# A change to a kernel

A Trainium2 kernel in raw Bass. Each change is traced through the code before it is run; then its result is given, and at the end why.

## The inputs

From the reference program:

~~~python
kernel_name = 'mk_decoder_postln_d2_seqx_r4_aec3b8'
~~~

The reference program's inputs, by name, type and shape:

~~~text
x: float32 [32, 128, 256]
ctx_1024: float32 [32, 128, 256]
mask_BxS2_bk0: bool [32, 128]
L0_attn_a_param: float32 [256]
L0_attn_w_in: float32 [8, 32, 32]
L0_attn_b_in: float32 [8, 32]
L0_attn_w_a: float32 [8, 32, 32]
L0_attn_b_a: float32 [8, 32]
L0_xattn_Wq: float32 [256, 256]
L0_xattn_Wk: float32 [256, 256]
L0_xattn_Wv: float32 [256, 256]
L0_ffn_wg: float32 [256, 8]
L0_ffn_w1: float32 [8, 256, 1024]
L0_ffn_b1: float32 [8, 1024]
L0_ffn_w2: float32 [8, 1024, 256]
L0_ffn_b2: float32 [8, 256]
L1_attn_wq: float32 [256, 2, 128]
L1_attn_wk: float32 [256, 2, 128]
L1_attn_wv: float32 [256, 2, 128]
L1_attn_wo: float32 [2, 128, 256]
L1_xattn_Wq: float32 [256, 256]
L1_xattn_bq: float32 [256]
L1_xattn_Wk: float32 [256, 256]
L1_xattn_bk: float32 [256]
L1_xattn_Wv: float32 [256, 256]
L1_xattn_bv: float32 [256]
L1_xattn_Wo: float32 [256, 256]
L1_xattn_bo: float32 [256]
L1_ffn_hasher_w: float32 [32, 256]
L1_ffn_keys: float32 [64, 32]
L1_ffn_values_down: float32 [64, 256, 32]
L1_ffn_values_up: float32 [64, 32, 256]
L1_ffn_scale: float32 [1]
~~~

## The kernel

This version passes the check below. Parts that the changes do not touch are left out, as marked.

~~~python
from contextlib import ExitStack
import numpy as np
import concourse.bass as bass
from concourse import mybir
F32 = mybir.dt.float32
BF16 = mybir.dt.bfloat16
F32R = mybir.dt.float32r
I32 = mybir.dt.int32
U8 = mybir.dt.uint8
ALU = mybir.AluOpType
ACT = mybir.ActivationFunctionType
AX = mybir.AxisListType.X
P = 128
B, S, D = 32, 128, 256
NC_ = D // P
UB = 2
T = UB * S
UNITS = B // UB
# ... lines 19 to 22 left out
SLOTS = E0 * CAP
# ... lines 24 to 29 left out
def constants():
# ... lines 31 to 48 left out
    first = (np.arange(NC_ * T) % S) == 0
# ... lines 50 to 73 left out
    at, parts, where = 0, [], {}
# ... lines 75 to 79 left out
class Arena:
    def __init__(self, nc, start, tile, size):
        self.nc, self.start, self.tile, self.size, self.at = nc, start, tile, size, 0
    def reset(self, at=0):
        self.at = at
    def take(self, shape, rounded=None):
        n = int(np.prod(shape[1:]))
        if rounded:
            self.at = -(-self.at // 8) * 8
        assert self.at + n <= self.size, (self.at + n, self.size)
        self.at += n
        if rounded:
            return self.view(rounded, self.at - n, shape)
        return self.shaped(self.tile[:, self.at - n:self.at], shape)
# ... lines 94 to 104 left out
class Unit:
    def __init__(self, i, c, m=2):
        self.i, self.c, self.m = i, c, m
        self.fixed = isinstance(i, int)
    @property
    def n(self):
        return self.c if self.fixed else self.i * self.m + self.c
    def div(self, k):
        return self.c // k if self.fixed else self.i * (self.m // k) + self.c // k
    @property
    def p(self):
        return self.c % 2
    def back(self, k):
        return Unit(self.i, self.c - k, self.m)
    def at(self, k, count):
        u = self.back(k)
        return u if not u.fixed or 0 <= u.n < count else None
# ... lines 122 to 131 left out
def done(eng, sem, u, per=1):
    if u.fixed and u.n < 0:
        return
    eng.wait_ge(sem, (u.n + 1) * per)
def landed(eng, sems, u, per=1):
    if u.fixed and u.n < 0:
        return
    eng.wait_ge(sems[u.p], (u.div(2) + 1) * (16 * per))
def landed4(eng, sems, u, per=1):
    if u.fixed and u.n < 0:
        return
    eng.wait_ge(sems[u.c % 4], (u.div(4) + 1) * (16 * per))
def decoder(nc, a, where, out):
    ctx = ExitStack()
    with ctx:
# ... lines 147 to 149 left out
        def sem(name):
            in_use.append(nc.alloc_semaphore(name))
            return in_use[-1]
        def sem2(name):
            return [sem(name + "_0"), sem(name + "_1")]
        psum = ctx.enter_context(nc.psum_tensor("psum", [P, 8, 512], F32))
        def bank(k):
            return psum[:, k, :]
        def units(ap):
            return ap.rearrange("(u b) s d -> u s b d", b=UB)
        NB = SLOTS // P
        cF_d = nc.dram_tensor("cF_d", [UNITS, P, NC_ * T], F32, kind="Internal").ap()
# ... lines 162 to 164 left out
        kv_d = nc.dram_tensor("kv_d", [UNITS, P, 2, NC_ * T], F32, kind="Internal").ap()
# ... lines 166 to 173 left out
        def table(name):
            at, n = where[name]
            return const[:, at:at + n]
# ... lines 177 to 199 left out
        arena_x = Arena(nc, -(-nc.sbuf_base // 32) * 32, sb("arena_x", [P, ARENA_X]), ARENA_X)
# ... lines 201 to 221 left out
        at = 0
# ... lines 223 to 246 left out
        for b in range(UB):
            late.append((bv2_b[:, b * D:(b + 1) * D],
                         a["L1_xattn_bv"].rearrange("(a n) -> a n", a=1).broadcast_to([P, D])))
        late.append((bo_b[:, :], a["L1_xattn_bo"].rearrange("(a n) -> a n", a=1).broadcast_to([P, D])))
        late.append((b2_b[:, :, :], a["L0_ffn_b2"].rearrange("(a e) n -> a e n", a=1).broadcast_to([P, E0, D])))
        late.append((scale_b[:, :], a["L1_ffn_scale"].rearrange("(a n) -> a n", a=1).broadcast_to([P, 1])))
# ... lines 253 to 255 left out
        def add(engine, part):
            phases[engine].append(part)
        def run_layer():
            with nc.Block() as block:
                @block.sync
                def _(eng):
                    for part in phases["sync"]:
                        part(eng)
                @block.tensor
                def _(eng):
                    for part in phases["tensor"]:
                        part(eng)
                @block.scalar
                def _(eng):
                    for part in phases["scalar"]:
                        part(eng)
                @block.vector
                def _(eng):
                    for part in phases["vector"]:
                        part(eng)
                @block.gpsimd
                def _(eng):
                    for part in phases["gpsimd"]:
                        part(eng)
# ... lines 280 to 302 left out
        def setup_tensor(pe):
# ... lines 304 to 307 left out
            nc.tensor.transpose(bank(6)[:, 0:B], mask_f[:, :], ident[0:B, 0:B]).then_inc(s_maskT, 1)
        def setup_vector(dve):
            dve.wait_ge(s_const, 16 * N_EARLY)
            nc.vector.tensor_scalar(mask_f[:, :], mask_in[:, :], -BIG, None, ALU.mult).then_inc(s_maskf, 1)
            dve.wait_ge(s_maskT, 1)
            nc.vector.tensor_copy(mask_key[:, :], bank(6)[:, 0:B]).then_inc(s_mask, 1)
# ... lines 314 to 316 left out
            nc.vector.tensor_scalar(hgate_b[:, :], vec[:, V_BIN:V_BIN + 4], 0.5, None, ALU.mult).then_inc(s_setup, 1)
            nc.vector.tensor_scalar(kb_par[:, 0, :], vec[:, V_BK:V_BK + 2], table("even_heads"), None,
                                    ALU.mult).then_inc(s_setup, 1)
            nc.vector.tensor_scalar(kb_par[:, 1, :], vec[:, V_BK:V_BK + 2], table("odd_heads"), None,
                                    ALU.mult).then_inc(s_setup, 1)
# ... lines 322 to 324 left out
            nc.vector.tensor_copy(causal_bf[:, :], table("causal")).then_inc(s_setup, 1)
# ... lines 326 to 330 left out
            nc.vector.tensor_scalar(pdecay[:, :], ndecay[:, :], 0.5, None, ALU.mult).then_inc(s_setup, 1)
            dve.wait_ge(s_setup, 9)
            nc.vector.tensor_scalar(ndecay[:, :], ndecay[:, :], -0.5, None, ALU.mult).then_inc(s_setup, 1)
# ... lines 334 to 357 left out
        def ln_apply(dve, u, src, dst, stats, sems):
            s_st, s_ag, s_rs, s_out = sems
            done(dve, s_rs, u)
            for b in range(UB):
                ins = nc.vector.tensor_scalar(dst[:, b, :], src[:, b, :], stats[:, b, 6:7], stats[:, b, 8:9],
                                              ALU.subtract, ALU.mult)
# ... lines 364 to 374 left out
        def project_features(dst, name, src):
            for m in range(NC_):
                for c in range(NC_):
                    ins = nc.tensor.matmul(dst[:, m * T:(m + 1) * T], w[name][:, c, m * P:(m + 1) * P],
                                           src[:, c, :], start=(c == 0), stop=(c == NC_ - 1))
            return ins
        def project_rows(dst, name, src):
            for b in range(UB):
                for c in range(NC_):
                    ins = nc.tensor.matmul(dst[:, b * D:(b + 1) * D], src[:, c, b * S:(b + 1) * S],
                                           w[name][:, c, :], start=(c == 0), stop=(c == NC_ - 1))
            return ins
# ... lines 387 to 415 left out
        arena_y.reset(12800)
# ... lines 417 to 420 left out
        a_in, a_inc, a_cst = sem2("a_in"), sem2("a_inc"), sem2("a_cst")
# ... lines 422 to 432 left out
        a_st = sem2("a_st")
        A_LAG = 6
        def a_sync(sp):
            def step(t):
# ... lines 437 to 443 left out
                if u4:
                    done(sp, a_cF, u4)
                    sp.dma_start(cF_d[u4.n], A["cF"][:, u4.p].rearrange("p c t -> p (c t)")).then_inc(a_cst[u4.p], 16)
# ... lines 447 to 449 left out
                if t.fixed and t.n == 2:
                    for dst, src in late:
                        sp.dma_start(dst, src).then_inc(s_late, 16)
                if t.fixed and t.n == UNITS:
                    m_weights(sp, Unit(0, 0))
                    m_weights(sp, Unit(0, 2))
                if t.fixed and t.n == UNITS + 1:
                    for k in range(2):
                        landed(sp, a_cst, Unit(0, 2 + k))
                    for k in range(4):
                        kv_load(sp, Unit(0, k, 4))
            pipelined(sp, UNITS, A_LAG, step)
        def a_tensor(pe):
# ... lines 463 to 471 left out
            def step(t):
# ... lines 473 to 541 left out
                if u3:
                    landed(pe, a_inc, u3)
# ... lines 544 to 546 left out
                if u0:
                    landed(pe, a_in, u0)
                    done(pe, a_thx, u0.back(1))
                    to_feature(bank(2), A["x"][:, u0.p]).then_inc(aT_x, 1)
                if t.fixed and t.n == UNITS + A_LAG - 2:
# ... lines 552 to 554 left out
                    kv_project(pe, Unit(0, 0, 4))
            pipelined(pe, UNITS, A_LAG, step)
        def a_scalar(act):
            act.wait_ge(s_setup, N_SETUP)
            act.wait_ge(a_init, 2)
            def step(t):
# ... lines 561 to 592 left out
                if u6:
                    done(act, aT_x2, u6)
                    done(act, a_logit, u6.back(2))
                    nc.scalar.activation(A["x2F"][:, u6.p], chunks(bank(0)), ACT.Copy).then_inc(a_x2F, 1)
                if u3:
                    done(act, aT_x1, u3)
                    done(act, a_q, u3.back(2))
                    nc.scalar.activation(A["x1F"][:, u3.p], chunks(bank(1)), ACT.Copy).then_inc(a_x1F, 1)
                if u6:
                    done(act, a_logit, u6)
                    nc.scalar.activation(logits[:, bass.ds(u6.n * UB, UB), :],
                                         bank(7)[:, 256:256 + UB * E0].rearrange("p (b e) -> p b e", e=E0),
                                         ACT.Copy).then_inc(a_lg, 1)
                if u4:
                    done(act, a_v, u4)
                    done(act, a_ret, u4.back(2))
                    nc.scalar.activation(A["v"][:, u4.p], seqs(bank(6)), ACT.Copy).then_inc(a_vs, 1)
                if u3:
                    done(act, aT_c, u3)
                    done(act, a_v, u3.back(2))
                    landed(act, a_cst, u3.back(2))
                    nc.scalar.activation(A["cF"][:, u3.p], chunks(bank(3)), ACT.Copy).then_inc(a_cF, 1)
                if u0:
                    done(act, aT_x, u0)
                    done(act, a_r1, u0.back(2))
                    nc.scalar.activation(A["xF"][:, u0.p], chunks(bank(2)), ACT.Copy).then_inc(a_xF, 1)
            pipelined(act, UNITS, A_LAG, step)
        def a_vector(dve):
            def bc(name, n):
                return table(name)[:, None, :].broadcast_to([P, n, S])
            def xpos(src, cos, sin, t1, t2, s_t):
                q = src.rearrange("p (c b s) -> p c b s", c=NC_, b=UB)
                nc.vector.tensor_tensor(t1.rearrange("p c (b s) -> p (c b) s", b=UB),
                                        src.rearrange("p (n s) -> p n s", s=S), bc(cos, NC_ * UB),
                                        ALU.mult).then_inc(s_t, 1)
                turn = table(sin).rearrange("p (c s) -> p c s", c=NC_)[:, :, None, :]
                nc.vector.tensor_tensor(t2.rearrange("p c (b s) -> p c b s", b=UB), q,
                                        turn.broadcast_to([P, NC_, UB, S]), ALU.mult).then_inc(s_t, 1)
            def step(t):
# ... lines 632 to 635 left out
                if u2:
                    p = u2.p
                    flat = {n: A[n][:, p].rearrange("p c t -> p (c t)") for n in ("inv", "h")}
                    flat |= {n: A[n].rearrange("p c t -> p (c t)") for n in ("u", "r")}
                    done(dve, a_thx, u2)
                    done(dve, a_mg, u2.back(2))
                    nc.vector.scalar_tensor_tensor(A["g"][:, p], A["thx"][:, p], 1.0, A["xF"][:, p], ALU.add,
                                                   ALU.mult).then_inc(a_g1, 1)
                    done(dve, a_cap, u2)
                    nc.vector.tensor_tensor_scan(flat["u"], flat["inv"], table("cap"), 1.0, ALU.mult,
# ... lines 646 to 650 left out
                if u5:
                    done(dve, a_score, u5)
                    done(dve, a_ret, u5.back(2))
                    nc.vector.tensor_tensor(A["sc"][:, u5.p], bank(7)[:, 0:UB * S].rearrange("p (b s) -> p b s", b=UB),
                                            bc("decay_t", UB), ALU.mult).then_inc(a_sc, 1)
# ... lines 656 to 659 left out
                if u2:
                    done(dve, a_xe, u2)
                    done(dve, a_r, u2)
                    nc.vector.tensor_tensor_scan(flat["h"], flat["r"], flat["h"], 0.0, ALU.mult,
# ... lines 664 to 686 left out
                if u5:
                    done(dve, aT_x2, u5.back(2))
                    landed(dve, a_st, u5.back(2))
# ... lines 690 to 695 left out
        def a_gpsimd(pool):
            def step(t):
# ... lines 698 to 700 left out
                if u2:
# ... lines 702 to 704 left out
                    nc.gpsimd.tensor_tensor(A["h"][:, u2.p], A["m"][:, u2.p], A["g"][:, u2.p],
                                            ALU.mult).then_inc(a_mg, 1)
                    done(pool, a_mg, u2)
                    nc.gpsimd.tensor_tensor(A["h"][:, u2.p], A["h"][:, u2.p],
                                            table("scan_eps")[:, :, None].broadcast_to([P, NC_, T]),
# ... lines 710 to 734 left out
        KB = TOP0 * B
        R = {}
        arena_x.reset()
        R["lane_oh"] = arena_x.take([P, KB, P])
        R["block_id"] = arena_x.take([P, KB, NB + 1])
        KV = {"kv": arena_x.take([P, 4, 2, NC_ * T])}
        for n in ("eq", "rk", "l2"):
            R[n] = arena_x.take([P, B, E0])
        R["oh"] = arena_x.take([P, TOP0, B, E0])
# ... lines 744 to 747 left out
        for n in ("m1", "m2", "mr", "ex"):
            R[n] = arena_x.take([P, B])
        for n in ("posk", "basek", "valid", "slot", "slot2", "lane"):
            R[n] = arena_x.take([P, TOP0, B])
        R["lane_i"] = arena_x.take([P, KB]).bitcast(I32).rearrange("p (c b) -> p c b", c=TOP0)
        R["sums"] = arena_x.take([P, NB + 1])
        arena_y.reset(10240)
        KV["cF"] = arena_y.take([P, 4, NC_, T])
        r_v = sem("r_v")
        r_ex, r_rank, r_oh, r_sums, r_rows = sem("r_ex"), sem("r_rank"), sem("r_oh"), sem("r_sums"), sem("r_rows")
        R_PARTS = 4
        RV_ONEHOT, RV_GAP = 11, 12
        per_parity = UNITS // 2
        def r_vector(dve):
            k = [0]
            def then(ins):
                k[0] += 1
                ins.then_inc(r_v, 1)
                dve.wait_ge(r_v, k[0])
            def over_e(ap, n=B):
                return ap[:, :, None].broadcast_to([P, n, E0])
            def first_max(src, m, oh):
                then(nc.vector.tensor_reduce(m, src, AX, ALU.max))
                then(nc.vector.tensor_tensor(R["eq"], src, over_e(m), ALU.is_equal))
                then(nc.vector.tensor_tensor(R["rk"], R["eq"], table("rank")[:, None, :].broadcast_to([P, B, E0]),
                                             ALU.mult))
                then(nc.vector.tensor_reduce(R["mr"], R["rk"], AX, ALU.max))
                then(nc.vector.tensor_tensor(oh, R["rk"], over_e(R["mr"]), ALU.is_equal))
# ... lines 776 to 778 left out
            then(nc.vector.scalar_tensor_tensor(R["l2"], R["oh"][:, 0], -BIG, logits[:, :, :], ALU.mult, ALU.add))
            first_max(R["l2"], R["m2"], R["oh"][:, 1])
            then(nc.vector.tensor_tensor(R["m2"], R["m2"], R["m1"], ALU.subtract))
            assert k[0] == RV_GAP
            dve.wait_ge(r_ex, 1)
            then(nc.vector.tensor_scalar(R["m1"], R["ex"], 1.0, None, ALU.add))
            then(nc.vector.reciprocal(gates[:, 0, :], R["m1"]))
            then(nc.vector.tensor_tensor(gates[:, 1, :], gates[:, 0, :], R["ex"], ALU.mult))
            dve.wait_ge(r_rank, 1)
            then(nc.vector.tensor_copy(R["tot"], bank(1).rearrange("p (k e) -> p e k", e=E0)))
            tot, inc = (R[n].rearrange("p e k -> p (e k)") for n in ("tot", "inc"))
            then(nc.vector.tensor_tensor_scan(inc, table("keep_seg"), tot, 0.0, ALU.mult, ALU.add))
            then(nc.vector.tensor_tensor(tot, inc, tot, ALU.subtract))
            then(nc.vector.tensor_tensor(R["pos"], bank(0).rearrange("p (k e) -> p k e", e=E0),
                                         R["tot"].rearrange("p e k -> p k e"), ALU.add))
            oh = R["oh"].rearrange("p c b e -> p (c b) e")
            flat = {n: R[n].rearrange("p c b -> p (c b)") for n in ("posk", "basek", "valid", "slot", "slot2", "lane")}
            then(nc.vector.tensor_tensor(R["sel"], R["pos"], oh, ALU.mult))
            then(nc.vector.tensor_reduce(flat["posk"], R["sel"], AX, ALU.add))
            then(nc.vector.tensor_tensor(R["sel"], oh, table("base")[:, None, :].broadcast_to([P, KB, E0]), ALU.mult))
            then(nc.vector.tensor_reduce(flat["basek"], R["sel"], AX, ALU.add))
            then(nc.vector.tensor_scalar(flat["valid"], flat["posk"], float(CAP), None, ALU.is_lt))
            then(nc.vector.tensor_tensor(gates[:, :, :], gates[:, :, :], R["valid"], ALU.mult))
            then(nc.vector.tensor_tensor(flat["slot"], flat["posk"], flat["valid"], ALU.mult))
            then(nc.vector.tensor_tensor(flat["slot"], flat["slot"], flat["basek"], ALU.add))
            then(nc.vector.tensor_copy(slot_g[:, :, :], R["slot"]))
            then(nc.vector.tensor_scalar(flat["slot2"], flat["valid"], -4.0 * SLOTS, 4.0 * SLOTS, ALU.mult, ALU.add))
            then(nc.vector.tensor_tensor(flat["slot2"], flat["slot2"], flat["slot"], ALU.add))
            then(nc.vector.tensor_scalar(R["lane_i"], slot_g[:, :, :], P - 1, None, ALU.bitwise_and))
            then(nc.vector.tensor_copy(R["lane"], R["lane_i"]))
            n = KB // R_PARTS
            for part in range(R_PARTS):
                at = slice(part * n, (part + 1) * n)
# ... lines 812 to 821 stand in the diff
                                    ALU.subtract).then_inc(r_rows, 1)
        def r_scalar(act):
            act.wait_ge(r_v, RV_GAP)
            nc.scalar.activation(R["ex"], R["m2"], ACT.Exp).then_inc(r_ex, 1)
        def r_ranks(pe):
            pe.wait_ge(r_v, RV_ONEHOT)
            oh = R["oh"].rearrange("p c b e -> p (c b e)")
            nc.tensor.matmul(bank(0), table("before"), oh, start=True, stop=True)
            nc.tensor.matmul(bank(1), table("ones"), oh, start=True, stop=True).then_inc(r_rank, 1)
        def r_slot_rows(pe, part):
            pe.wait_ge(r_oh, 2 * (part + 1))
            n = KB // R_PARTS
            for k in range(part * n, (part + 1) * n):
                ins = nc.tensor.matmul(bank(6)[:, 0:NB + 1], R["lane_oh"][:, k, :], R["block_id"][:, k, :],
                                       start=(k == 0), stop=(k == KB - 1))
            if part == R_PARTS - 1:
# ... lines 838 to 843 stand in the diff
        def kv_project(pe, u):
            landed4(pe, kv_in, u)
            done(pe, kv_s, u.back(2), 2)
            project_features(bank(2 + 2 * u.p), "L1_xattn_Wk", KV["cF"][:, u.c % 4])
            project_rows(bank(3 + 2 * u.p), "L1_xattn_Wv", KV["cF"][:, u.c % 4]).then_inc(kv_p, 1)
        def kv_tensor(pe):
# ... lines 850 to 868 stand in the diff
            for k in range(2):
# ... lines 870 to 882 stand in the diff
        add("scalar", kv_scalar)
        add("tensor", kv_tensor)
        add("sync", r_sync)
        MT = 512
        MS = MT // P
# ... lines 888 to 890 left out
        arena_y.reset()
        arena_x.reset()
# ... lines 893 to 904 left out
        m_w, m_b1 = sem2("m_w"), sem("m_b1")
        m_in, m_T, m_xh, m_xF = sem2("m_in"), sem("m_T"), sem("m_xh"), sem("m_xF")
        m_hp, m_hs, m_hh, m_hl, m_yp, m_y = (sem("m_" + n) for n in ("hp", "hs", "hh", "hl", "yp", "y"))
        m_wa, m_wb, m_ws = sem("m_wa"), sem("m_wb"), sem("m_ws")
        m_st = sem2("m_st")
# ... lines 910 to 917 left out
        def m_gpsimd(pool):
# ... lines 919 to 921 left out
            for n in range(TILES):
                u = Unit(0, n)
# ... lines 924 to 930 left out
        def m_sync(sp):
            def step(t):
                v = t.back(-2)
                if t.c % 2 == 0 and not (t.fixed and not 2 <= t.n < TILES - 2):
                    done(sp, m_yp, t.back(1))
                    m_weights(sp, v)
                u = t.at(2, TILES)
                if u:
                    done(sp, m_y, u, 2)
# ... lines 940 to 951 stand in the diff
                    w2 = [x.rearrange("p (c d) -> p c d", c=HC) for x in (M["w_high"][:, wb, 1], M["w2_low"][:, wb])]
                    pe.wait_ge(m_ws, (u.div(2) + 1) * 2 * PIECES)
                    done(pe, m_xF, u, 2)
                    for m in range(HC):
                        if m >= 4:
# ... lines 957 to 964 left out
                if u0:
                    landed(pe, m_in, u0, MS)
# ... lines 967 to 982 left out
        def m_scalar(act):
            def step(t):
# ... lines 985 to 1001 left out
                if u0:
                    done(act, m_T, u0)
                    done(act, m_hp, u0.back(2), HC)
                    for c in range(NC_):
                        nc.scalar.activation(M["xF"][:, u0.p, 0, c, :], bank(c), ACT.Copy).then_inc(m_xh, 1)
            pipelined(act, TILES, 1, step, unroll=4, peel=4)
        def m_vector(dve):
            def split_piece(v, which, k):
# ... lines 1010 to 1012 left out
                if not (v.fixed and n == 0):
# ... lines 1014 to 1019 left out
            def step(t):
                u = t.at(1, TILES)
                if u:
                    v = u.back(-2)
                    more = not (v.fixed and v.n >= TILES)
# ... lines 1025 to 1044 left out
                if u:
                    done(dve, m_yp, u)
                    landed(dve, m_st, u.back(2))
                    for k in range(2):
                        nc.vector.tensor_tensor(M["y"][:, u.p, 2 * k:2 * k + 2, :], seqs(bank(6 + k)),
                                                b2_b[:, bass.ds(u.div(2), 1), :].broadcast_to([P, 2, D]),
                                                ALU.add).then_inc(m_y, 1)
            dve.wait_ge(m_w[0], 32)
            for which in range(2):
                for k in range(PIECES):
                    split_piece(Unit(0, 0), which, k)
# ... lines 1056 to 1066 left out
        arena_y.reset()
# ... lines 1068 to 1087 left out
        c_in, c_y, c_st = sem2("c_in"), sem2("c_y"), sem2("c_st")
        c_idx, c_mix, c_x3T, c_q, c_k, c_v, c_S, c_pT, c_o, c_wo = (
            sem("c_" + n) for n in ("idx", "mix", "x3T", "q", "k", "v", "S", "pT", "o", "wo"))
        c_x3F, c_q2, c_k2, c_vs, c_ex, c_pTs, c_os = (
            sem("c_" + n) for n in ("x3F", "q2", "k2", "vs", "ex", "pTs", "os"))
        c_qt, c_qr, c_kt, c_kr, c_mx, c_sub, c_sum, c_p = (
            sem("c_" + n) for n in ("qt", "qr", "kt", "kr", "mx", "sub", "sum", "p"))
        ln3 = [sem("ln3_" + n) for n in ("st", "ag", "rs", "out")]
# ... lines 1096 to 1103 stand in the diff
                    sp.dma_start(C["x2"][:, u.p], x2_u[u.n]).then_inc(c_in[u.p], 16)
                u = t.at(5, UNITS)
                if u:
                    done(sp, c_x4, u)
                    sp.dma_start(x4_u[u.n], C["x4"][:, u.p]).then_inc(c_st[u.p], 16)
                if t.fixed and t.n == 0:
# ... lines 1110 to 1115 stand in the diff
        def ln_shift(dve, u, stats, sems):
            done(dve, sems[0], u, 2)
            done(dve, sems[2], u.back(1), 2)
            nc.vector.tensor_scalar(stats[:, :, 9:10], stats[:, :, 7:8], LN_EPS, None, ALU.add)
            nc.vector.tensor_scalar(stats[:, :, 10:11], stats[:, :, 6:7], -1.0, None, ALU.mult).then_inc(sems[1], 1)
        def root_and_shift(pool, u, stats, sems):
# ... lines 1122 to 1125 left out
            nc.gpsimd.tensor_tensor(stats[:, :, 11:12], stats[:, :, 10:11], stats[:, :, 8:9],
                                    ALU.mult).then_inc(sems[2], 1)
# ... lines 1128 to 1133 left out
        def c_gpsimd(pool):
# ... lines 1135 to 1137 left out
            def step(t):
# ... lines 1139 to 1141 left out
                if u:
                    landed(pool, c_y, u.back(2), 4)
# ... lines 1144 to 1155 left out
                    root_and_shift(pool, u0, C_st3, ln3)
                if u1:
                    rope_sum(u1, C["q"][:, u1.p], C["t2q"], c_qt, c_qr)
                    rope_sum(u1, C["k"], C["t2k"], c_kt, c_kr)
            pipelined(pool, UNITS, C_LAG, step, unroll=4)
# ... lines 1161 to 1166 stand in the diff
                for h in range(H1):
                    for c in range(NC_):
                        ins = nc.tensor.matmul(bank(k)[:, h * T:(h + 1) * T], w[name][:, c, h * P:(h + 1) * P],
                                               C["x3F"][:, c, :], start=(c == 0), stop=(c == NC_ - 1))
                ins.then_inc(s_out, 1)
            def step(t):
# ... lines 1173 to 1186 left out
                if u2:
# ... lines 1188 to 1192 left out
                    nc.tensor.matmul(bank(4), ident_bf[:, :],
                                     causal_bf[:, None, :].broadcast_to([P, UB * H1, S]), start=True, stop=False,
# ... lines 1195 to 1222 left out
                if u3:
# ... lines 1224 to 1226 left out
                        nc.tensor.matmul(bank(7)[:, b * D:(b + 1) * D], ident, C["x3"][:, u3.c % 4, b, :],
                                         start=True, stop=False)
                        for h in range(H1):
                            ins = nc.tensor.matmul(bank(7)[:, b * D:(b + 1) * D], C["oF"][:, h, b * S:(b + 1) * S],
                                                   w["L1_attn_wo"][:, h, :], start=False, stop=(h == H1 - 1))
# ... lines 1232 to 1237 stand in the diff
                    done(act, c_x3T, u1)
                    done(act, c_v, u1.back(1))
                    nc.scalar.activation(C["x3F"], chunks(bank(0)), ACT.Copy).then_inc(c_x3F, 1)
                if u3:
                    done(act, c_pT, u3)
                    done(act, c_o, u3.back(1))
                    nc.scalar.activation(C["pT"], heads(bank(5)), ACT.Copy).then_inc(c_pTs, 1)
                if u4:
                    landed(act, c_st, u4.back(2))
                    ln_result(act, u4, seqs(bank(7)), C["x4"][:, u4.p], C_st4, ln4)
                if u1:
                    done(act, c_qt, u1)
                    done(act, c_S, u1.back(2))
                    nc.scalar.activation(C["q"][64:P, u1.p], bank(1)[64:P, :].rearrange("p (h t) -> p h t", h=H1),
                                         ACT.Copy).then_inc(c_q2, 1)
# ... lines 1253 to 1261 left out
                if u3:
                    done(act, c_o, u3)
                    done(act, c_wo, u3.back(1))
                    nc.scalar.activation(C["oF"], chunks(bank(6)), ACT.Copy).then_inc(c_os, 1)
                if u1:
                    done(act, c_kt, u1)
                    done(act, c_S, u1.back(1))
                    nc.scalar.activation(C["k"][64:P], bank(2)[64:P, :].rearrange("p (h t) -> p h t", h=H1),
                                         ACT.Copy).then_inc(c_k2, 1)
# ... lines 1271 to 1273 left out
                if u2:
                    done(act, c_sum, u2)
                    for n in range(UB * H1):
                        ins = nc.scalar.activation(C["e"][:, u2.p, n, :], C["e"][:, u2.p, n, :], ACT.Copy,
                                                   scale=C["rec"][:, n:n + 1])
                    ins.then_inc(c_p, 1)
                if u1:
                    done(act, c_v, u1)
                    done(act, c_o, u1.back(2))
                    nc.scalar.activation(C["v"][:, u1.p], seqs(bank(3)), ACT.Copy).then_inc(c_vs, 1)
            pipelined(act, UNITS, C_LAG, step, unroll=4)
        def c_vector(dve):
            def rope_products(src, dst, t2, s_t):
                s3 = heads(src)
                d3, t3 = heads(dst.rearrange("p h t -> p (h t)")), heads(t2.rearrange("p h t -> p (h t)"))
                def tb(name, lo, hi):
                    return table(name)[lo:hi, None, :].broadcast_to([hi - lo, UB * H1, S])
                nc.vector.tensor_tensor(d3[0:64], s3[0:64], tb("rope_cos", 0, 64), ALU.mult)
                nc.vector.tensor_tensor(t3[0:32], s3[32:64], tb("rope_sin", 32, 64), ALU.mult)
                nc.vector.tensor_tensor(t3[32:64], s3[0:32], tb("rope_sin", 0, 32), ALU.mult).then_inc(s_t, 1)
            def mix(u, k):
                for b in range(UB):
                    ins = nc.vector.scalar_tensor_tensor(
                        C["r"][:, b, :], C["y"][:, u.p, k, b, :], gates[:, k, bass.ds(u.n * UB + b, 1)],
                        C["x2"][:, u.p, b, :] if k == 0 else C["r"][:, b, :], ALU.mult, ALU.add)
                ins.then_inc(c_mix, 1)
            def step(t):
# ... lines 1301 to 1306 left out
                if u0:
                    landed(dve, c_in, u0)
                    landed(dve, c_y, u0, 4)
# ... lines 1310 to 1317 left out
                if u2:
# ... lines 1319 to 1322 left out
                    nc.vector.tensor_scalar(C["less"], C["mx"], 1.0 / P, None, ALU.mult).then_inc(c_sub, 1)
# ... lines 1324 to 1343 left out
        arena_x.reset()
# ... lines 1345 to 1349 left out
        X["mask_u8"] = arena_x.take([P, B * S // 4]).bitcast(U8)
# ... lines 1351 to 1367 left out
        x_in, x_st = sem2("x_in"), sem2("x_st")
# ... lines 1369 to 1377 left out
        def seq_done(eng, s, u, b, per=1, k=None):
            if u.fixed and u.n < 0:
                return
            if b < 0:
                u, b = u.back(1), b + 2
                if u.fixed and u.n < 0:
# ... lines 1384 to 1386 left out
        def e_load(sp, u):
            done(sp, x_xb, u.back(2))
            done(sp, x_xT, u.back(2))
            landed(sp, c_st, u)
# ... lines 1391 to 1393 left out
            sp.dma_start(X["kv"][:, u.p], kv_d[u.n]).then_inc(x_in[u.p], 16)
# ... lines 1395 to 1397 left out
        def e_sync(sp):
            def step(t):
                u = t.at(0, UNITS)
                if u and not (u.fixed and u.n < E_EARLY):
                    e_load(sp, u)
                if t.fixed and t.n == 1:
# ... lines 1404 to 1409 left out
                if t.fixed and t.n == UNITS - 1:
                    d_load(sp, Unit(0, 0, 4))
                    d_load(sp, Unit(0, 1, 4))
            pipelined(sp, UNITS, E_LAG, step, unroll=4, peel=4, tail=E_TAIL)
            e_store(sp, Unit(0, UNITS - 2, 4))
            for part, per in ((x_ks, 4), (x_vs, 1), (x_q, 1), (x_mask, 1), (x_xb, 1)):
                sp.wait_ge(part, UNITS * per)
            d_spread(sp, Unit(0, 0, 4), None)
        def e_gpsimd(pool):
            def step(t):
# ... lines 1420 to 1423 left out
                if u:
                    landed(pool, x_in, u, 2)
# ... lines 1426 to 1430 left out
                    if t.fixed and t.n == 0:
# ... lines 1432 to 1443 left out
        def e_output(pe, u):
            seq_done(pe, x_at, u, 1)
            project_rows(bank(6), "L1_xattn_Wo", X["aF"]).then_inc(x_wo, 1)
        D0, D1 = Unit(0, 0, 4), Unit(0, 1, 4)
        def e_tensor(pe):
            for part in (c_os, c_ex, c_pTs):
                pe.wait_ge(part, UNITS)
            pe.wait_ge(x_one, 6)
            def scores(u, b):
                seq_done(pe, x_mT, u, b - 1)
                for quad in range(4):
                    row = slice(32 * quad, 32 * quad + 1)
                    nc.tensor.matmul(bank(quad), mask_one[row, :],
                                     X["mask"][row, u.p, None, b * S:(b + 1) * S].broadcast_to([1, 4, S]),
# ... lines 1458 to 1500 left out
            def step(t):
                u0, u1, u2, u3 = (t.at(k, UNITS) for k in range(4))
                if t.fixed and t.n == 1:
                    for part in (c_x3F, c_qr, c_kr, c_q2, c_k2, c_vs, c_x4):
                        pe.wait_ge(part, UNITS)
# ... lines 1506 to 1534 left out
                if u0:
                    landed(pe, x_in, u0, 2)
# ... lines 1537 to 1552 left out
                if u0:
                    done(pe, x_xF, u0)
                    project_features(bank(6), "L1_xattn_Wq", X["x4F"]).then_inc(x_q, 1)
# ... lines 1556 to 1560 left out
        def e_scalar(act):
# ... lines 1562 to 1567 left out
            def less_rows(u, b):
                seq_done(act, x_mxT, u, b)
                seq_done(act, x_less, u.back(1), b, 2)
                nc.scalar.activation(X["mT"][:, b, :], bank(0)[:, 0:P], ACT.Copy).then_inc(x_mT, 1)
            def step(t):
# ... lines 1573 to 1590 left out
                if u0:
                    landed(act, x_in, u0, 2)
                    seq_done(act, x_less, u0.back(2), 1, 2)
                    for par, name in enumerate(("even_heads", "odd_heads")):
                        for c in range(NC_):
                            nc.scalar.activation(X["k"][:, u0.p, par, c * T:(c + 1) * T],
                                                 X["kv"][:, u0.p, 0, c * T:(c + 1) * T], ACT.Identity,
                                                 bias=kb_par[:, par, c:c + 1],
                                                 scale=table(name)).then_inc(x_ks, 1)
                    done(act, x_xT, u0)
                    done(act, x_q, u0.back(1))
                    nc.scalar.activation(X["x4F"], chunks(bank(6)), ACT.Copy).then_inc(x_xF, 1)
# ... lines 1603 to 1625 left out
        def e_result(dve, u):
            landed(dve, x_st, u.back(2))
            ln_apply(dve, u, X["r"], X["x5"][:, u.p], X_st, ln5)
        def e_vector(dve):
# ... lines 1630 to 1635 left out
            nc.vector.tensor_copy(X["pick"], table("pick")[:, :, None].broadcast_to([P, 4, P])).then_inc(x_one, 1)
# ... lines 1637 to 1643 left out
            def normalise(u, b):
# ... lines 1645 to 1649 left out
                nc.vector.tensor_tensor(X["aF"][:, :, b * S:(b + 1) * S],
                                        bank(7)[:, 0:D].rearrange("p (c s) -> p c s", c=NC_), X["rec"],
                                        ALU.mult).then_inc(x_at, 1)
            def step(t):
# ... lines 1654 to 1674 left out
                if u0:
                    landed(dve, x_in, u0, 2)
# ... lines 1677 to 1684 left out
                if t.fixed and 4 <= t.n < 8:
# ... lines 1686 to 1691 left out
                if t.fixed and UNITS - 4 <= t.n < UNITS:
# ... lines 1693 to 1706 left out
        arena_y.reset()
        arena_w.reset(N_KEEP)
# ... lines 1709 to 1730 left out
        arena_x.reset()
        K["w"] = arena_x.take([P, 2, WH, T])
        assert arena_x.at <= 4608
        arena_x.reset(4608)
# ... lines 1735 to 1738 left out
        d_in, d_st = sem2("d_in"), sem2("d_st")
        d_wst, d_wl = sem("d_wst"), sem2("d_wl")
# ... lines 1741 to 1767 left out
        def d_load(sp, u):
            landed(sp, d_st, u.back(4))
            landed(sp, x_st, u)
            sp.dma_start(K["x5"][:, u.c % 4], x5_u[u.n]).then_inc(d_in[u.p], 16)
        def d_spread(sp, u, before):
# ... lines 1773 to 1778 left out
            for half in range(2):
                if before:
                    slice_done(sp, d_g, before, 4 * half + 3)
                for q in range(4):
                    sp.dma_start(K["w"][32 * q:32 * q + 32, half],
                                 rows[q, None, half * WH:(half + 1) * WH, :].broadcast_to([32, WH, T])
                                 ).then_inc(d_wl[half], 16)
        def d_sync(sp):
            def step(t):
# ... lines 1788 to 1790 left out
                if t.fixed and t.n == 2:
                    e_store(sp, Unit(0, UNITS - 1, 4))
# ... lines 1793 to 1797 left out
            pipelined(sp, UNITS, D_LAG, step, unroll=4, first=2)
# ... lines 1799 to 1894 left out
        def d_take_turned(act, u, k):
# ... lines 1896 to 1898 left out
            nc.scalar.activation(K["x5F"][:, u.p], chunks(bank(k)), ACT.Copy).then_inc(d_xF, 1)
        def d_take_hash(act, u, k):
            done(act, d_h, u)
            done(act, d_sim, u.back(1))
            nc.scalar.activation(K["hF"], bank(k)[0:PD, 0:T], ACT.Copy).then_inc(d_hF, 1)
        def d_take_similar(act, u):
            done(act, d_sim, u)
            done(act, d_top, u.back(1), N_TOP)
            nc.scalar.activation(K["sim"], bank(1)[:, T:T + UB * NE1].rearrange("p (b e) -> p b e", b=UB),
                                 ACT.Copy).then_inc(d_sims, 1)
# ... lines 1909 to 1911 left out
        def d_high_x5(act, u):
            done(act, d_xF, u)
            slice_done(act, d_z, u.back(2), SL - 1)
            nc.scalar.activation(K["x5P"][:, u.p, 0], K["x5F"][:, u.p], ACT.Copy).then_inc(d_xh, 1)
        def d_take_weights(act, u):
            done(act, d_wTp, u)
            done(act, d_wst, u.back(1), 32)
            nc.scalar.activation(K["wT"], bank(1)[:, T + S:T + 2 * S], ACT.Copy).then_inc(d_wT, 1)
        def d_scalar(act):
            def high(u, s):
                slice_done(act, d_g, u, s)
                slice_done(act, d_up, u, s - 4)
                nc.scalar.activation(K["gP"][:, s % 4, 0], K["g"][:, s % 2], ACT.Copy).then_inc(d_gh, 1)
# ... lines 1925 to 2003 left out
        def d_vector(dve):
            def step(t):
                u1, u2, u3 = t.at(1, UNITS), t.at(2, UNITS), t.at(3, UNITS)
                for s in range(SL):
                    if u2:
# ... lines 2009 to 2011 left out
                        nc.vector.scalar_tensor_tensor(z, K["th"][:, s % 2].rearrange("p k t -> p (k t)"), 1.0, z,
                                                       ALU.add, ALU.mult).then_inc(d_t, 1)
# ... lines 2014 to 2017 left out
                        nc.vector.tensor_tensor(K["g"][:, s % 2], z,
                                                K["w"][:, s // 4, 2 * (s % 4):2 * (s % 4) + 2, :]
                                                .rearrange("p k t -> p (k t)"), ALU.mult).then_inc(d_g, 1)
# ... lines 2021 to 2028 left out
                    if s == 3 and u3:
                        slice_done(dve, d_up, u3, SL - 1)
                        done(dve, d_out, u3.back(1))
                        nc.vector.scalar_tensor_tensor(K["r"], K["x5"][:, u3.c % 4], 2.0, seqs(bank(6 + u3.p)),
                                                       ALU.mult, ALU.add).then_inc(d_r, 1)
# ... lines 2034 to 2044 left out
def kernel(**inputs):
# ... lines 2046 to 2048 left out
    table, where = constants()
# ... lines 2050 to 2064 left out
~~~

## The check

Each version is built for the chip and then run in the instruction-level simulator with its race detector on. The run must end, and the outputs must be finite and agree with the reference within bounds. A version can fail by a data race, a semaphore race, a deadlock, NaN or inf, wrong values, a read of memory that it has not written, or a refusal by the build. The simulator fills memory that was never written with NaN and refuses most reads of bytes that still belong to an earlier tile. The race detector takes semaphore waits and drains, with what follows from them, as order. Queue order serves between TensorE's matmuls and transposes, except in the row-tile case below; on another engine it does not order a compute instruction's write after an earlier compute instruction's read, whatever the distance. It also counts as data races, when nothing orders them, two engines on one PSUM bank and 32-partition quadrant, reads included; two matmuls from different row tiles of one tiling mode into one bank and quadrant; and two Pool instructions in which different Q7 cores both read or both write the same 16 partitions, the cores being counted from each operand's start partition. A wait on an engine's compute instruction covers its earlier compute instructions. Most reads of SBUF or PSUM bytes last written under another tensor's name are refused, padding included.

## Change 1, to the kernel above

~~~diff
--- before.py
+++ after.py
@@ -812,10 +812,13 @@
                 nc.vector.tensor_tensor(R["lane_oh"][:, at, :], flat["lane"][:, at, None].broadcast_to([P, n, P]),
                                         table("lane")[:, None, :].broadcast_to([P, n, P]),
                                         ALU.is_equal).then_inc(r_oh, 1)
-                for j in range(part * n, (part + 1) * n):
-                    ins = nc.vector.tensor_scalar(R["block_id"][:, j, :], table("block"), flat["slot2"][:, j:j + 1],
-                                                  table("token")[:, j % B:j % B + 1], ALU.is_le, ALU.mult)
-                ins.then_inc(r_oh, 1)
+                then(nc.vector.tensor_tensor(R["block_id"][:, at, :],
+                                             flat["slot2"][:, at, None].broadcast_to([P, n, NB + 1]),
+                                             table("block")[:, None, :].broadcast_to([P, n, NB + 1]), ALU.is_ge))
+                first = (part * n) % B
+                nc.vector.tensor_tensor(R["block_id"][:, at, :], R["block_id"][:, at, :],
+                                        table("token")[:, first:first + n, None].broadcast_to([P, n, NB + 1]),
+                                        ALU.mult).then_inc(r_oh, 1)
             dve.wait_ge(r_sums, 1)
             then(nc.vector.tensor_copy(R["sums"], bank(6)[:, 0:NB + 1]))
             nc.vector.tensor_tensor(slot_row[:, :], R["sums"][:, 0:NB], R["sums"][:, 1:NB + 1],
@@ -838,6 +841,7 @@
                 ins.then_inc(r_sums, 1)
         kv_in, kv_st = ([sem(f"{n}_{k}") for k in range(4)] for n in ("kv_in", "kv_st"))
         kv_p, kv_s = sem("kv_p"), sem("kv_s")
+        KV_FIRST = 9
         def kv_load(sp, u):
             done(sp, kv_p, u.back(4))
             sp.dma_start(KV["cF"][:, u.c % 4].rearrange("p c t -> p (c t)"), cF_d[u.n]).then_inc(kv_in[u.c % 4], 16)
@@ -850,19 +854,19 @@
             for s, per in ((a_dec, 1), (a_vs, 1), (a_qr, 1), (a_qp, 2), (a_kt, 2), (a_r2, 1), (a_sc, 1),
                            (a_x1F, 1), (a_x2F, 1), (a_lg, 1)):
                 pe.wait_ge(s, UNITS * per)
-            for n in range(1, UNITS):
+            for n in range(1, KV_FIRST):
                 kv_project(pe, Unit(0, n, 4))
                 if n == 1:
                     r_ranks(pe)
-                if 6 <= n < 6 + R_PARTS:
-                    r_slot_rows(pe, n - 6)
+                if n >= KV_FIRST - R_PARTS:
+                    r_slot_rows(pe, n - (KV_FIRST - R_PARTS))
         def kv_scalar(act):
             def step(u):
                 done(act, kv_p, u)
                 landed4(act, kv_st, u.back(4))
                 nc.scalar.activation(KV["kv"][:, u.c % 4, 0], bank(2 + 2 * u.p), ACT.Copy).then_inc(kv_s, 1)
                 nc.scalar.activation(KV["kv"][:, u.c % 4, 1], bank(3 + 2 * u.p), ACT.Copy).then_inc(kv_s, 1)
-            for n in range(UNITS):
+            for n in range(KV_FIRST):
                 step(Unit(0, n, 4))
         def r_sync(sp):
             sp.wait_ge(s_setup, N_SETUP)
@@ -870,13 +874,13 @@
                 sp.wait_ge(a_cst[k], 16 * per_parity)
             sp.wait_ge(a_lg, UNITS)
             def step(t):
-                u0, u2 = t.at(0, UNITS), t.at(2, UNITS)
+                u0, u2 = t.at(0, KV_FIRST), t.at(2, KV_FIRST)
                 if u0 and u0.n >= 4:
                     kv_load(sp, u0)
                 if u2:
                     done(sp, kv_s, u2, 2)
                     sp.dma_start(kv_d[u2.n], KV["kv"][:, u2.c % 4]).then_inc(kv_st[u2.c % 4], 16)
-            for n in range(UNITS + 2):
+            for n in range(KV_FIRST + 2):
                 step(Unit(0, n, 4))
         add("vector", r_vector)
         add("scalar", r_scalar)
@@ -940,12 +944,12 @@
                     sp.dma_start(y_t[u.n], M["y"][:, u.p]).then_inc(m_st[u.p], 16)
             pipelined(sp, TILES, 2, step, unroll=4, peel=4)
         def m_tensor(pe):
-            pe.wait_ge(kv_s, 2 * UNITS)
+            pe.wait_ge(kv_s, 2 * KV_FIRST)
             def step(t):
                 u = t.at(1, TILES)
                 if t.fixed and t.n == 1:
                     for k in range(4):
-                        pe.wait_ge(kv_st[k], 16 * (UNITS // 4))
+                        pe.wait_ge(kv_st[k], 16 * ((KV_FIRST + 3 - k) // 4))
                 if u:
                     wb = (u.c // 2) % 2
                     w1 = [x.rearrange("p (c h) -> p c h", c=NC_) for x in (M["w_high"][:, wb, 0], M["w1_low"][:, wb])]
@@ -1096,8 +1100,37 @@
         ln4 = [sem("ln4_" + n) for n in ("st", "ag", "rs", "out")]
         c_x3, c_x4 = ln3[3], ln4[3]
         C_LAG = 5
+        KV_REST = UNITS - KV_FIRST
+        arena_x.reset(9216)
+        KV["cF_rest"] = arena_x.take([P, KV_REST, NC_, T])
+        arena_x.reset(13312)
+        KV["kv_rest"] = arena_x.take([P, 4, 2, NC_ * T])
+        kr_in, kr_st = sem2("kr_in"), [sem(f"kr_st_{k}") for k in range(4)]
+        kr_p, kr_s = sem("kr_p"), sem("kr_s")
+        def kv_rest_load(sp, k):
+            sp.dma_start(KV["cF_rest"][:, k].rearrange("p c t -> p (c t)"),
+                         cF_d[KV_FIRST + k]).then_inc(kr_in[k % 2], 16)
+        def kv_rest_tensor(pe):
+            for k in range(KV_REST):
+                landed(pe, kr_in, Unit(0, k))
+                done(pe, kr_s, Unit(0, k - 2), 2)
+                project_features(bank(4 + 2 * (k % 2)), "L1_xattn_Wk", KV["cF_rest"][:, k])
+                project_rows(bank(5 + 2 * (k % 2)), "L1_xattn_Wv", KV["cF_rest"][:, k]).then_inc(kr_p, 1)
+            pe.wait_ge(kr_s, 2 * KV_REST)
+        def kv_rest_scalar(act):
+            for k in range(KV_REST):
+                act.wait_ge(kr_p, k + 1)
+                landed4(act, kr_st, Unit(0, k - 4, 4))
+                for j in range(2):
+                    nc.scalar.activation(KV["kv_rest"][:, k % 4, j], bank(4 + 2 * (k % 2) + j),
+                                         ACT.Copy).then_inc(kr_s, 1)
+                act.wait_ge(kr_s, 2 * (k + 1))
+                act.dma_start(kv_d[KV_FIRST + k], KV["kv_rest"][:, k % 4]).then_inc(kr_st[k % 4], 16)
         def c_sync(sp):
             def step(t):
+                if t.fixed and t.n < 2:
+                    for k in ((0, 1), range(2, KV_REST))[t.n]:
+                        kv_rest_load(sp, k)
                 u = t.at(0, UNITS)
                 if u:
                     done(sp, c_mix, u.back(2), 2)
@@ -1110,6 +1143,8 @@
                     sp.dma_start(X["mask_u8"], a["mask"].rearrange("(a b) s -> a (b s)", a=1)
                                  .broadcast_to([P, B * S])).then_inc(x_mask_in, 16)
                 if t.fixed and t.n == UNITS:
+                    for k in range(4):
+                        sp.wait_ge(kr_st[k], 16 * ((KV_REST + 3 - k) // 4))
                     for k in range(E_EARLY):
                         e_load(sp, Unit(0, k, 4))
             pipelined(sp, UNITS, C_LAG, step, unroll=4)
@@ -1161,6 +1196,7 @@
         def heads(ap):
             return ap.rearrange("p (n s) -> p n s", s=S)
         def c_tensor(pe):
+            kv_rest_tensor(pe)
             def project(u, k, name, s_out, read):
                 for r in read:
                     done(pe, r, u.back(1))
@@ -1232,6 +1268,7 @@
                     ins.then_inc(c_wo, 1)
             pipelined(pe, UNITS, C_LAG, step, unroll=4)
         def c_scalar(act):
+            kv_rest_scalar(act)
             def step(t):
                 u0, u1, u2, u3, u4 = (t.at(k, UNITS) for k in (1, 2, 3, 4, 5))
                 if u1:
~~~

### Trace

**Step 1. The diff in order.**
- r_vector: 16 `tensor_scalar` per part become two `tensor_tensor` (`is_ge`, then `mult`) on `R["block_id"]`. The first counts on `r_v`, the second on `r_oh`.
- `KV_FIRST = 9`: `kv_tensor`, `kv_scalar` and `r_sync` handle units 0..8. The slot-row parts move to n = 5..8.
- m_tensor: the `kv_s` wait becomes 18 and the `kv_st[k]` waits follow 9 units.
- Before c_sync: `KV_REST = 7`, `KV["cF_rest"]` and `KV["kv_rest"]` in arena_x, semaphores `kr_in` (2), `kr_st` (4), `kr_p`, `kr_s`, and three new helpers.
- c_sync: loads k = 0, 1 at t = 0 and k = 2..6 at t = 1, with `kr_st` waits at t = UNITS.
- c_tensor and c_scalar begin with the rest projection (banks 4..7) and its copy-out.

**Step 2. Is the new block_id the same value?** The old form is (block <= slot2) * token. The new one is (slot2 >= block) * token. KB = 64 and n = 16, so parts 0..3 give `first` = 0, 16, 0, 16, and j % B runs 0..15, 16..31, 0..15, 16..31. The values agree. Shapes are [P, 16, NB+1] throughout, and both inputs are in SBUF on VectorE, which is legal.

**Step 3. Does the in-place multiply read finished bytes?** `then(...)` increments `r_v` and waits for that count before the multiply is issued, which the Trainium skill page on VectorE asks for, since DRAIN alone does not make a same-engine read-after-write safe. PE waits `r_oh >= 2 * (part + 1)`: `lane_oh` gives one and the multiply gives the other. The `r_v` thresholds 11 and 12 are passed earlier, so the added counts disturb neither. Closed.

**Step 4. First-half counts.** PE runs n = 1..8, with unit 0 already projected in a_tensor. n = 5, 6, 7, 8 give parts 0, 1, 2, 3, and the last waits `r_oh >= 8`, which four parts supply. `r_ranks` at n = 1 precedes them, so no cycle forms. `kv_s` reaches 2 * 9 = 18. `r_sync` runs t = 0..10: loads 4..8, stores 0..8. Stores per `kv_st`: k = 0 has units 0, 4, 8, and (9+3)//4 = 3. k = 1, 2, 3 have two each, and 11//4, 10//4, 9//4 are 2. All waits can be met exactly.

**Step 5. Space.** One unit is NC_ * T = 512 words. `cF_rest` covers 9216..12800 and `kv_rest` 13312..17408. `KB * E0` fills a 512-word bank, so E0 = 8; `b2_b` is indexed by tile // 2, so an expert has two 512-slot tiles, SLOTS = 8192 and NB = 64. The earlier router takes 8192 + 4160 + 4096 + 768 + 512 = 17728 words before its further tiles, so ARENA_X exceeds 17408. The assert holds.

**Step 6. Are PSUM banks 4..7 free when c_tensor starts?** The first projection waits on `kr_in`, whose DMA SP issues only after m_sync passed `done(sp, m_y, u, 2)` for the last tile. By then VectorE has read banks 6 and 7, and everything feeding them is finished. For k = 2, PE waits `kr_s >= 2`, which is ACT's two copies of banks 4 and 5. The closing `pe.wait_ge(kr_s, 14)` separates the c phase. No bank conflict is visible.

**Step 7. Do the new tiles overlap live M, C or X tiles?** `kv_rest_load` has no wait of its own. SP has passed the last `m_y`, so PE and VectorE are through with M, but in the printed lines the last two stores of `M["y"]` are not waited for on SP. The places of `M["y"]`, of the C tiles, of `X["mask_u8"]` and of `X["pick"]` are in left-out lines. This stays open.

**Step 8. Output side.** ACT waits `kr_s >= 2 * (k + 1)` before its `dma_start`, so the copies are done. Slot reuse at k = 4, 5, 6 waits `kr_st[0], [1], [2] >= 16`. At the end the units per semaphore are 2, 2, 2, 1, and (7+3-k)//4 gives 10//4 = 2, 9//4 = 2, 8//4 = 2, 7//4 = 1. SP waits for these before `e_load` issues. Each `kr_st` has one DMA in flight at a time, since the next on it follows ACT's wait.

**Step 9. Can `kr_in` waits be met by other increments?** The load is `.then_inc(kr_in[k % 2], 16)`, so `kr_in[0]` takes k = 0, 2, 4, 6 and `kr_in[1]` takes k = 1, 3, 5. At t = 0 SP issues k = 0 and 1. Then the `c_in` part runs with `done(sp, c_mix, u.back(2), 2)`, which returns at once because unit -2 is negative. At t = 1 SP issues k = 2, 3, 4, 5, 6 in one loop; unit -1 is also negative. In the printed lines nothing on SP waits for `kr_p` or for an earlier load.

PE's first wait is `landed(pe, kr_in, Unit(0, 0))`, that is `kr_in[0] >= 16`. Four DMAs of 16 may be in flight on that semaphore. Per the Trainium skill's DMA page, a DMA's 16 increments come from up to 16 engines finishing independently, and two DMAs in flight sharing one semaphore can fill each other's count. For example, k = 0 gives 14 and k = 2 gives 2, and the wait passes with part of `cF_rest[0]` missing.

Wait 32 for k = 2 has the same trouble with k = 4 and 6; wait 16 on `kr_in[1]` has it with k = 3 and 5. Only 64 and 48, the last totals, are unambiguous.

**Step 10. Does anything close this?** The old `kv_load` has `done(sp, kv_p, u.back(4))` with four semaphores, so a new DMA on a semaphore is issued only after PE has passed the wait for the former one. `kv_rest_load` has seven separate slots, which removes slot reuse but also the wait that kept one load per semaphore. Issuing all from SP gives no completion order, since completion is not FIFO per issuing engine. The suspicion stands.

**Step 11. Deadlock check of the start of c.** SP's steps 0 and 1 need nothing from PE, PE's rest loop needs `kr_in` and `kr_s`, and ACT's needs `kr_p` and its own stores. Both reach the c pipeline. A step with `t.at(5, UNITS)` needs at least five fixed trips, so t = 1 is fixed.

**Step 12. Weighing.** The router rewrite, the counts and the PSUM banks hold. The fault is the `kr_in` pair shared by up to four unordered loads, present on every schedule because SP has no wait between them. It is met at PE's first wait in c_tensor. An arena overlap from step 7 could show as a data race but rests on unseen lines. The forecast is a semaphore race on `kr_in`.

Verdict before the run: it fails with a semaphore race (chance of passing: 5 in 100).

### Result

The version failed with a semaphore race.

~~~text
SemaphoreRace: PE (I-7223) waits for semaphore $139 kr_in_0 >= 16, which can be met by SP (I-6474) (incremented it to 16) and also by SP (I-6480) (incremented it to 48): on hardware the wait may pass after either.
~~~

## Trying a fix

Steps 9 and 10 of the trace found this fault. The message's `kr_in_0 >= 16` is PE's `landed(pe, kr_in, Unit(0, k))` at k = 0; SP's I-6474 (to 16) and I-6480 (to 48) fit the k = 0 and k = 4 loads of `kv_rest_load`. Each wait must count every unordered load in flight on its semaphore.

~~~diff
--- before.py
+++ after.py
@@ -1110,8 +1110,8 @@
         def kv_rest_load(sp, k):
             sp.dma_start(KV["cF_rest"][:, k].rearrange("p c t -> p (c t)"),
-                         cF_d[KV_FIRST + k]).then_inc(kr_in[k % 2], 16)
+                         cF_d[KV_FIRST + k]).then_inc(kr_in[min(k // 2, 1)], 16)
         def kv_rest_tensor(pe):
             for k in range(KV_REST):
-                landed(pe, kr_in, Unit(0, k))
+                pe.wait_ge(kr_in[min(k // 2, 1)], 16 * (2 if k < 2 else KV_REST - 2))
                 done(pe, kr_s, Unit(0, k - 2), 2)
                 project_features(bank(4 + 2 * (k % 2)), "L1_xattn_Wk", KV["cF_rest"][:, k])
~~~

`kr_in[0]` now takes k = 0, 1 and PE waits for 32; `kr_in[1]` takes k = 2..6 and PE waits for 80. Both are final totals, so no uncounted load can meet them, and no semaphore is added. SP issues both groups without needing PE, so no cycle forms. The `kr_st` waits already keep one store in flight per semaphore. The remaining risk is a data race over arena_x or `M["y"]`, whose places are not printed. Chance of passing: 77 in 100.

The patched version passed the check.

The run confirms that final totals on the two semaphores end the race; the patched version was not run on a chip. The patch cures the fault but adds more order than the data need: PE's k = 0 also waits for load 1, and k = 2 for loads 3 to 6. The arena_x and `M["y"]` doubt, resting on left-out lines, did not show under this check.

## Why change 1 failed

The rule that decides the case comes from the message and from the Trainium skill's DMA page: a DMA's increments come from engines that finish independently, so an unordered load can fill the count meant for another. Before the change, `kv_load` was protected by four semaphores and `done(sp, kv_p, u.back(4))`.

A chip could be harmed (not run): PE could project a `cF_rest` slot that has partly landed.

The trace in hindsight. The trace's forecast was right. Step 9 decided it, by listing the loads on each semaphore and finding no SP wait between them; step 10 confirmed it against `kv_load`.

Step 5 inferred E0, NB and the arena bound, step 7 left the placement of `M["y"]` and the C and X tiles open, and step 11 inferred the fixed trips of `pipelined`. All three lean on left-out lines. The patched version keeps the same arenas and the counts of steps 4 and 8, and its pass shows no fault in them under this check. The counts follow from printed lines; the places of the tiles in left-out lines are not settled for a chip.

To carry over. When a change gives each load its own buffer slot and drops the wait for slot reuse, check whether that wait also kept one DMA per semaphore in flight. If loads then share a semaphore, list every increment that can land before each wait.
